# A change to a kernel

A Trainium2 kernel in raw Bass. Each change is traced through the code before it is run; then its result is given, and at the end why.

## The inputs

From the reference program:

~~~python
kernel_name = 'mk_adj_preln_d4_adj_r2_af1c97'
~~~

The reference program's inputs, by name, type and shape:

~~~text
x: float32 [1354, 256]
adj: float32 [1354, 1354]
L0_gnn_weight: float32 [256, 256]
L0_gnn_learnable_diag_1: float32 [256]
L0_gnn_bias: float32 [256]
L1_gnn_W_sa: float32 [256, 256]
L1_gnn_a_sa: float32 [1, 512]
L1_gnn_W_gcnb: float32 [256, 256]
L1_gnn_b_gcnb: float32 [256]
L1_gnn_Wa: float32 [1, 512]
L1_gnn_ba: float32 [1]
L1_gnn_Wb: float32 [1, 512]
L1_gnn_bb: float32 [1]
L2_gnn_W_stack: float32 [2, 256, 512]
L3_gnn_W1: float32 [256, 64]
L3_gnn_W2: float32 [64, 64]
L3_gnn_W3: float32 [256, 64]
L3_gnn_U1: float32 [2, 256, 256]
L3_gnn_U2: float32 [2, 256, 256]
L3_gnn_U3: float32 [2, 256, 256]
L3_gnn_gamma: float32 [256]
L3_gnn_beta: float32 [256]
~~~

## The kernel

This version passes the check below. Parts that the changes do not touch are left out, as marked.

~~~python
from contextlib import ExitStack
import concourse.bass as bass
from concourse import mybir
F32 = mybir.dt.float32
F32R = mybir.dt.float32r
U32 = mybir.dt.uint32
ALU = mybir.AluOpType
ACT = mybir.ActivationFunctionType
AX = mybir.AxisListType
P = 128
N = 1354
NT = -(-N // P)
NP = NT * P
D = 256
KB = D // P
BANK = 512
# ... lines 17 to 21 left out
PIECES = [(0, 4), (4, 8), (8, NT)]
BASE_BITS = 0x38000000
TOP_BIT = 26
SEARCH_BITS = 27
# ... lines 26 to 40 stand in the diff
        return
    eng.wait_ge(sem, value)
def pipeline(eng, *steps, peel=3, first=0, ring=2):
    def turn(t, place, static):
        for lag, step in steps:
# ... lines 46 to 57 left out
def later(step, first):
    def rest(t, place):
        if not isinstance(t, int) or t >= first:
            step(t, place)
    return rest
def each_tile(eng, step):
    with eng.Fori(0, NT, 1) as t:
        step(t)
def build(nc, x, adjT, w0, d0, b0, w_sa, a_sa, w_gc, b_gc, wa, ba, wb, bb, w_l2, w1, w2, w3, u1, u2, u3, gamma,
          beta, out):
    with ExitStack() as ctx:
        def sb(name, shape, dt=F32, at=ctx):
            return at.enter_context(nc.sbuf_tensor(name, shape, dt))
        def sem(name):
            return ctx.enter_context(nc.semaphore(name))
        X = sb("x_rows", [P, NT, D])
# ... lines 74 to 88 stand in the diff
        ident = sb("ident", [P, P])
        onezero = sb("onezero", [P, NT, 2])
        ticks = sb("ticks", [P, 40])
        bcast = sb("bcast", [P, D])
        stats = sb("stats", [P, NT, 6])
        mv = sb("mean_var", [P, NT, 2])
        var = sb("var_eps", [P, NT])
# ... lines 96 to 99 left out
        nmax, zsum, rz, rowsum, rrow, colsum, rcol = (small[:, k, :] for k in range(7))
        cut, mass, bits, cand, keep, zkept, rkept, target = (small[:, 7 + k, :] for k in range(8))
        den, rden, ra = (small[:, 15 + k, :] for k in range(3))
        nudged, relu_sum, sign_sum, upper, below, above, strict, ties, qlim, short, over, acc, open_, tied, bad = (
# ... lines 104 to 107 left out
        flags = sb("flags", [P, 3])
        real = sb("real_row", [P, 1])
        flag_i = sb("flag_int", [1, 3], U32)
# ... lines 111 to 117 left out
        raw = TMP[:, 0:KB * 520].rearrange("p (k n) -> p k n", k=KB)
# ... lines 119 to 121 left out
        with ExitStack() as scope:
            AT = sb("adj_t", [P, NT, NP], F32, scope)
# ... lines 124 to 132 left out
            with ExitStack() as s2:
                TH = sb("whs_t_hi", [P, 4, NP], F32R, s2)
                TL = sb("whs_t_lo", [P, 4, NP], F32R, s2)
# ... lines 136 to 147 stand in the diff
                TQH = sb("qk_t_hi", [P, 2, NP], F32R, s4)
                TQL = sb("qk_t_lo", [P, 2, NP], F32R, s4)
            with ExitStack() as s5:
# ... lines 151 to 156 left out
            VQH = sb("wqk_hi", [P, KB, D], F32R, scope)
# ... lines 158 to 163 left out
        SC = ctx.enter_context(nc.psum_tensor("scores", [P, 3 * BANK], F32))
        TP = ctx.enter_context(nc.psum_tensor("turned_ps", [P, 3 * BANK], F32))
        OUT = [ctx.enter_context(nc.psum_tensor(f"out{b}", [P, BANK], F32)) for b in range(2)]
        pbank = [[SC[:, 0:BANK], SC[:, BANK:2 * BANK], SC[:, 2 * BANK:]],
# ... lines 168 to 171 left out
        ld_adj, ld_small, ld_l1, ld_w, ld_late, stored = (sem(n) for n in (
            "ld_adj", "ld_small", "ld_l1", "ld_w", "ld_late", "stored"))
        consts = sem("consts")
        raw_ready = sem("raw_ready")
        w_hi, w_lo = sem("w_hi"), sem("w_lo")
        w12_t, w12_c, w12_m, w12_d = (sem(n) for n in ("w12_t", "w12_c", "w12_m", "w12_d"))
        var_ready, std_ready, norm_ready = sem("var_ready"), sem("std_ready"), sem("norm_ready")
        h_rows = sem("h_made")
        staged = sem("rows_staged")
        turned = sem("rows_turned")
        turn_hi, turn_lo = sem("turn_hi"), sem("turn_lo")
        projected = sem("projected")
        proj_hi, proj_read = sem("proj_hi"), sem("proj_read")
        strip_hi, strip_lo = sem("strip_hi"), sem("strip_lo")
        gathered, gather_read = sem("gathered"), sem("gather_read")
        q_staged, scored, maxed, exped = (sem(n) for n in ("q_staged", "scored", "maxed", "exped"))
        strip_turned, masked, kept = sem("strip_turned"), sem("masked"), sem("kept")
# ... lines 189 to 195 stand in the diff
        tie_step = {name: sem(f"tie_step_{name}") for name in KEEP}
        second_look = {name: sem(f"second_look_{name}") for name in KEEP}
        pads = sem("pads")
        col_sums = sem("col_sums")
        dve_done = sem("dve_done")
        fin, x_beta = sem("final_rows"), sem("x_plus_beta")
        dve_mid, dve_tail, dve_seq = (sem(n) for n in ("dve_mid", "dve_tail", "dve_seq"))
        fin_a = sem("final_scaled")
        block = ctx.enter_context(nc.Block())
        def w_rows(w):
            return w.rearrange("(k p) n -> p k n", p=P)
# ... lines 207 to 214 left out
                return t * P, P
            return None, 0
        def turned_products(t, r, banks):
# ... lines 218 to 223 stand in the diff
        def _(sp):
            for k, (t0, t1) in enumerate(PIECES):
                sp.dma_start(X[:, t0:t1, :],
                             x[t0 * P:t1 * P, :].rearrange("(t p) d -> p t d", p=P)).then_inc(ld_x[k], 16)
            sp.dma_start(d1[:, :], d0.rearrange("(k p) -> p k", p=P), allow_slow_non_contiguous=True).then_inc(ld_small, 16)
            sp.dma_start(bcast[:, :], b0.rearrange("(a n) -> a n", a=1).broadcast_to([P, D])).then_inc(ld_small, 16)
            sp.dma_start(raw[:, :, 0:D], w_rows(w0)).then_inc(ld_w, 16)
# ... lines 231 to 243 left out
            sp.wait_ge(turned, PJ["L1"] + NT)
            sp.dma_start(raw[:, :, 0:64], w_rows(w1)).then_inc(ld_w, 16)
            sp.dma_start(raw[0:64, 0, 64:128], w2).then_inc(ld_w, 16)
            sp.wait_ge(w12_m, 1)
            sp.dma_start(raw[:, :, 0:2 * D], w_rows(w_l2[0])).then_inc(ld_w, 16)
            sp.wait_ge(strip_lo, STR["L2a"] + NT)
            sp.wait_ge(strip_hi, STR["L2a"] + NT)
# ... lines 251 to 269 stand in the diff
                sp.dma_start(out[t0 * P:full * P, :].rearrange("(t p) d -> p t d", p=P),
                             Y[:, t0:full, :]).then_inc(stored, 16)
            sp.dma_start(out[full * P:N, :], Y[0:N - full * P, full, :]).then_inc(stored, 16)
# ... lines 273 to 280 stand in the diff
        def _(pool):
            pool.memset(ident[:, :], 0.0).then_inc(consts, 1)
            pool.memset(onezero[:, :, :], 0.0).then_inc(consts, 1)
# ... lines 284 to 286 left out
            pool.memset(onezero[:, :, 0:1], 1.0).then_inc(consts, 1)
            pool.memset(same_tile[:, :, 1:9], 1.0).then_inc(consts, 1)
            pool.memset(same_tile[:, :, 0:1], 0.0).then_inc(consts, 1)
            pool.affine_select(out=real[:, :], in_=onezero[:, 0, 1:2], compare_op=ALU.is_ge, fill=1.0,
                               base=-(N - (NT - 1) * P), pattern=[[0, 1]], channel_multiplier=1).then_inc(consts, 1)
            def lo_of_tmp(name, src):
                def step(t, b):
                    wait(pool, strip_hi, STR[name] + t + 1)
                    wait(pool, gathered, GA[name] + t - 1)
                    pool.tensor_tensor(SL[:, b, :, :], jrows(src[b]), SH[:, b, :, :].bitcast(F32),
                                       ALU.subtract).then_inc(strip_lo, 1)
                return step
            def stage_q(s0, kb, src_hi, src_lo, dst_hi, dst_lo):
                def step(t, b):
                    wait(pool, scored, s0 + t - 1)
                    pool.tensor_copy(dst_hi(b), src_hi[:, 0:kb, cols(t)])
                    pool.tensor_copy(dst_lo(b), src_lo[:, 0:kb, cols(t)]).then_inc(q_staged, 1)
# ... lines 304 to 306 left out
            def q_a(s0):
                return stage_q(s0, 1, TQH, TQL, lambda b: AQH[:, b:b + 1, :], lambda b: AQL[:, b:b + 1, :])
            for name in ("L2a", "L2b"):
# ... lines 310 to 319 stand in the diff
                pipeline(pool, (0, q_a(SCO[name])))
                if name == "A0":
                    pool.wait_ge(ld_late, 32)
# ... lines 323 to 325 left out
        def _(act):
            def split_w(name, dst, src):
                act.wait_ge(raw_ready, WPREP[name])
                act.activation(dst, src, ACT.Copy).then_inc(w_hi, 1)
# ... lines 330 to 333 left out
            def stage_norm(p0):
                def step(t, r):
                    wait(act, turned, p0 + t - 3)
                    act.activation(rows_in[:, r:r + 1, :], X[:, bass.ds(t, 1), :], ACT.Relu,
                                   bias=nmr[:, bass.ds(t, 1)], scale=rstd[:, bass.ds(t, 1)]).then_inc(staged, 1)
                return step
            def stage_copy(p0, src):
                def step(t, r):
                    wait(act, turned, p0 + t - 3)
                    act.activation(rows_in[:, r:r + 1, :], src[:, bass.ds(t, 1), :], ACT.Copy).then_inc(staged, 1)
                return step
            def turn(p0):
                def step(t, r):
                    wait(act, turned, p0 + t + 1)
                    wait(act, projected, p0 + t - 2 - r % 2)
                    act.activation(hT_H[:, :, r, :], turned_bank(r % 2), ACT.Copy).then_inc(turn_hi, 1)
                return step
            def evac(p0, *parts):
                def step(t, r):
                    wait(act, projected, p0 + t + 1)
                    ins = None
                    for part in parts:
                        done = part(t, r)
                        ins = ins if done is None else done
                    ins.then_inc(proj_hi, 1)
                return step
            def project_rows(p0, stage, *parts, peel=7, before=()):
                pipeline(act, (2, turn(p0)), (0, stage), *before, (4, evac(p0, *parts)), peel=peel, ring=RT)
            def turned_part(dst, banks):
                def part(t, r):
                    for c, n, src, which in turned_products(t, r, banks):
                        ins = act.activation(dst(c, n)[:, which, :], src, ACT.Copy)
                    return ins if turned_products(t, r, banks) else None
                return part
            def copy_part(dst, bank, c0, n, scale=None):
                def part(t, r):
                    b = r % 2
                    if scale is None:
                        return act.activation(dst(t), pbank[b][bank][:, c0:c0 + n], ACT.Copy)
# ... lines 373 to 383 stand in the diff
                    wait(act, gathered, GA[name] + t - 1)
                    act.activation(SH[:, b, :, :], jrows(src[b]), ACT.Copy).then_inc(strip_hi, 1)
                return step
            def exp_l2(s0):
                def step(t, b):
                    wait(act, maxed, s0 + t + 1)
                    wait(act, strip_turned, s0 + t - 1)
                    act.activation(expt[b][:, 0:N], SC[:, 0:N], ACT.Exp, bias=nmax[:, bass.ds(t, 1)],
                                   accum_out=zsum[:, bass.ds(t, 1)]).then_inc(exped, 1)
# ... lines 393 to 396 left out
            root("L0")
            act.wait_ge(w_lo, WPREP["L0"])
            project_rows(PJ["L0"], stage_norm(PJ["L0"]), copy_part(lambda t: F1[:, bass.ds(t, 1), 0:D], 0, D, D))
# ... lines 400 to 406 stand in the diff
            project_rows(
                PJ["L1"], stage_norm(PJ["L1"]), copy_part(lambda t: F1[:, bass.ds(t, 1), 0:D + 2], 0, 0, D + 2),
                copy_part(lambda t: SLB[:, cols(t)], 2, 0, P))
            act.wait_ge(projected, PJ["L1"] + NT)
            act.wait_ge(proj_read, PJ["L1"] + NT)
# ... lines 412 to 438 left out
            def norm_h(t, r=0):
                act.activation(H[:, bass.ds(t, 1), :], X[:, bass.ds(t, 1), :], ACT.Relu, bias=nmr[:, bass.ds(t, 1)],
                               scale=rstd[:, bass.ds(t, 1)]).then_inc(h_rows, 1)
            for name in ("L2a", "L2b"):
# ... lines 443 to 445 left out
                act.wait_ge(w_lo, WPREP[name])
                act.wait_ge(gathered, GA[name])
                project_rows(
                    PJ[name], stage_norm(PJ[name]) if name == "L2a" else stage_copy(PJ[name], H), copy_part(lambda t: FH[:, bass.ds(t, 1), 0:D], 0, 0, D),
                    turned_part(lambda c, n: TH[:, :, bass.ds(c, n)], 2),
                    before=[(1, norm_h)] if name == "L2a" else [])
                act.wait_ge(pads, 1)
# ... lines 453 to 480 stand in the diff
                    act.activation(E[:, bass.ds(t, 1), :], [SC, TP][b][:, 0:N], ACT.Exp, bias=nmax[:, bass.ds(t, 1)],
                                   accum_out=zsum[:, bass.ds(t, 1)]).then_inc(exped, 1)
                return step
            def coarse(name):
                out2 = UA[:, :, :].rearrange("p t d -> p (t d)")
                before = COARSE_BITS["A0"] if name == "A1" else 0
                with act.Fori(0, COARSE_BITS[name], 1) as i:
                    act.wait_ge(cand_ready, i + (before + 1))
                    for k in range(2 * ACT_TILES):
                        t = DVE_TILES + k // 2
                        if k >= 2:
                            act.wait_ge(act_step, i * (2 * ACT_TILES) + (before * 2 * ACT_TILES + k - 1))
                        act.activation(out2[:, (k % 2) * N:(k % 2 + 1) * N], E[:, t, :],
                                       [ACT.Relu, ACT.Sign][k % 2], bias=nudged[:, t:t + 1],
                                       accum_out=[relu_sum, sign_sum][k % 2][:, t:t + 1]).then_inc(act_step, 1)
            def strip_of_turned(name):
                def step(t, b):
                    wait(act, strip_turned, SCO[name] + t + 1)
# ... lines 499 to 506 stand in the diff
            act.wait_ge(gather_read, GA["A0"] + NT)
            act.wait_ge(w_lo, WPREP["L3a"])
            project_rows(
                PJ["L3a"], stage_copy(PJ["L3a"], UA), copy_part(lambda t: H[:, bass.ds(t, 1), :], 0, D, D),
# ... lines 511 to 516 stand in the diff
            act.activation(std[:, :], var[:, :], ACT.Sqrt).then_inc(std_ready, 1)
            act.wait_ge(norm_ready, NORM["end"])
            def last(t):
                act.activation(Y[:, bass.ds(t, 1), :], Y[:, bass.ds(t, 1), :], ACT.Identity,
                               bias=nmr[:, bass.ds(t, 1)], scale=rstd[:, bass.ds(t, 1)]).then_inc(fin_a, 1)
            each_tile(act, last)
        @block.tensor
        def _(pe):
# ... lines 525 to 535 left out
            def rows_times(r, dst, wh, wl, c0, n):
                terms = [(hT_H, wh), (hT_L, wh), (hT_H, wl)]
                for m, (left, right) in enumerate(terms):
                    for k in range(KB):
                        ins = pe.matmul(dst, left[:, k, r, :], right[:, k, c0:c0 + n], start=(m == 0 and k == 0),
                                        stop=(m == 2 and k == KB - 1))
                return ins
# ... lines 543 to 549 left out
            def turned_blocks(t, r, wh, wl, blocks):
                ins = None
                for k in range(blocks):
                    _, n = turned_width(t, r)
                    if n:
                        bank = pbank[r // 2][1 + k // 2]
# ... lines 556 to 558 left out
                def step(t, r):
                    wait(pe, turn_lo, p0 + t + 1)
                    wait(pe, turn_hi, p0 + t + 1)
                    wait(pe, proj_read, p0 + t - 1)
                    wait(pe, proj_hi, p0 + t - 1)
                    body(t, r).then_inc(projected, 1)
                return step
            def project_rows(p0, body, peel=7):
                pipeline(pe, (1, turn(p0)), (3, project(p0, body)), peel=peel, ring=RT)
            def gather(name, *groups):
# ... lines 569 to 579 left out
            def gather_adj(bank, features, t, n):
                for j in range(NT):
                    ins = pe.matmul(bank[:, 0:n], AT[:, j, cols(t)], features[:, j, 0:n], start=(j == 0),
                                    stop=(j == NT - 1))
                ins.then_inc(gathered, 1)
            def gather_l0(t, b):
                wait(pe, gather_read, GA["L0"] + t - 1)
                gather_adj(OUT[b], F1, t, D)
# ... lines 588 to 594 stand in the diff
                    pe.wait_ge(gather_read, GAL1A[t - 1])
                for j in range(NT):
                    ins = pe.matmul(OUT[1][:, 0:D + 1], jrows(l1_strip[t % 3])[:, j, :], F2[:, j, 0:D + 1],
                                    start=(j == 0), stop=(j == NT - 1))
                ins.then_inc(gathered, 1)
            def gather_whole(name):
                def step(t, b):
                    wait(pe, strip_hi, STR[name] + t + 1)
                    wait(pe, gather_read, GA[name] + t - 1)
                    for j in range(NT):
                        ins = pe.matmul(OUT[b][:, 0:D], KT[:, b, j, :], H[:, j, :], start=(j == 0), stop=(j == NT - 1))
                    ins.then_inc(gathered, 1)
# ... lines 607 to 619 left out
                def step(t, b):
                    wait(pe, exped, s0 + t + 1)
                    wait(pe, masked, m0 + t)
                    for j in range(NT):
                        ins = pe.transpose(TP[:, j * P:(j + 1) * P], expt[b][:, j * P:(j + 1) * P], ident[:, :])
                    ins.then_inc(strip_turned, 1)
# ... lines 626 to 637 left out
                def step(t, b):
                    wait(pe, kept, KEEP[name] + t + 1)
                    wait(pe, strip_hi, STR[name] + t - 1)
                    for j in range(NT):
                        ins = pe.transpose(turned_a[b][:, j, :], kept_t[b][:, j * P:(j + 1) * P], ident[:, :])
                    ins.then_inc(strip_turned, 1)
# ... lines 644 to 654 left out
            def proj_l1(t, r):
                bank = pbank[r % 2]
# ... lines 657 to 679 left out
            for name in ("L2a", "L2b"):
                pe.wait_ge(w_lo, WPREP[name])
                pe.wait_ge(w12_d, 1)
                pe.wait_ge(gather_read, GA[name])
                pe.wait_ge(masked, MSK[name])
                if name != "L2a":
                    pe.wait_ge(exped, SCO[name])
                project_rows(PJ[name], proj_l2)
# ... lines 688 to 706 stand in the diff
                return ins if both is None else both
            def proj_l3q(t, r):
                both = turned_blocks(t, r, VQH, VQL, 2)
                return both if both is not None else pe.transpose(pbank[r // 2][1][:, 0:P], ident[:, :], ident[:, :])
            project_rows(PJ["L3q"], proj_l3q)
            for name, pj in (("A0", "L3q"), ("A1", "L3a")):
# ... lines 713 to 722 stand in the diff
                    pe.wait_ge(gather_read, GA["A0"] + NT)
                    project_rows(PJ["L3a"], proj_l3a)
        @block.vector
        def _(dve):
            seq = [0]
            def then(ins):
                seq[0] += 1
                ins.then_inc(dve_seq, 1)
                dve.wait_ge(dve_seq, seq[0])
            base = {}
            def chain(s, per_tile):
                b0_ = base.get(id(s), 0)
                base[id(s)] = b0_ + NT * per_tile
                def link(t, k, ins):
                    ins.then_inc(s, 1)
                    dve.wait_ge(s, t * per_tile + (b0_ + k))
                return link
            def stat(t, src):
                return dve.bn_stats(stats[:, bass.ds(t, 1), :], src[:, bass.ds(t, 1), :])
            def norm_stats(name):
# ... lines 743 to 750 left out
            def split_w(name, dst, src, hi):
                dve.wait_ge(w_hi, WPREP[name])
                dve.tensor_tensor(dst, src, hi.bitcast(F32), ALU.subtract).then_inc(w_lo, 1)
            def turn(p0):
                def step(t, r):
                    wait(dve, turn_hi, p0 + t + 1)
                    wait(dve, projected, p0 + t - 2 - r % 2)
                    dve.tensor_tensor(hT_L[:, :, r, :], turned_bank(r % 2), hT_H[:, :, r, :].bitcast(F32),
                                      ALU.subtract).then_inc(turn_lo, 1)
# ... lines 760 to 764 left out
            def mark(s):
                tick().then_inc(s, 1)
            def evac(p0, body):
                def step(t, r):
                    wait(dve, projected, p0 + t + 1)
                    wait(dve, proj_hi, p0 + t + 1)
                    body(t, r).then_inc(proj_read, 1)
                return step
            def project_rows(p0, body, peel=7):
                pipeline(dve, (2, turn(p0)), (4, evac(p0, body)), peel=peel, ring=RT)
            def lo_of_turned(t, r, dst_lo, dst_hi, banks):
                ins = None
                for c, n, src, which in turned_products(t, r, banks):
                    ins = lo(dst_lo[:, which, bass.ds(c, n)], src, dst_hi[:, which, bass.ds(c, n)])
# ... lines 779 to 790 stand in the diff
                    body(t, b).then_inc(gather_read, 1)
                return step
            one = lambda a, t: a[:, bass.ds(t, 1)]
            row = lambda a, t, n=D: a[:, bass.ds(t, 1), 0:n]
# ... lines 795 to 857 left out
            def mask_l1(t):
                dve.wait_ge(e_raw, t + 1)
                e = jrows(l1_strip[t % 3])
                dve.scalar_tensor_tensor(out=e, in0=AT[:, :, cols(t)], scalar=0.0, in1=e, op0=ALU.not_equal,
                                         op1=ALU.mult).then_inc(masked, 1)
# ... lines 863 to 868 stand in the diff
                dve.wait_ge(gate_out, t + 1)
                dve.tensor_scalar(tab[:, t, :], tab[:, t, :], 1.0, None, ALU.add).then_inc(dve_tail, 1)
                dve.wait_ge(gathered, GAL1A[t])
                link_t(t, 2, dve.tensor_scalar(den[:, t:t + 1], OUT[1][:, D:D + 1], 1e-5, None, ALU.add))
                dve.tensor_tensor(den[:, t:t + 1], den[:, t:t + 1], tab[:, t, 0:1], ALU.mult).then_inc(dve_tail, 1)
# ... lines 874 to 878 left out
            def add_piece(k):
                t0, t1 = PIECES[k]
# ... lines 881 to 892 left out
            dve.wait_ge(ld_w, LD["L2a"])
            mark(raw_ready)
            split_w("L2a", WL[:, :, 0:2 * D], raw[:, :, 0:2 * D], WH[:, :, 0:2 * D])
            read_l1a(NT - 1)
            add_piece(0)
            add_piece(1)
# ... lines 899 to 904 stand in the diff
            ins.then_inc(pads, 1)
            mark(x_l1)
            for name in ("L2a", "L2b"):
                last = name == "L2b"
                if last:
                    dve.wait_ge(gather_read, GA["L2a"] + NT)
# ... lines 911 to 927 left out
                def read_l2(t, b):
# ... lines 929 to 934 left out
                    if last:
                        link2(t, 3, ins)
                        link2(t, 4, dve.tensor_tensor(row(X, t), row(X, t), row(H, t), ALU.add))
                        ins = stat(t, X)
# ... lines 939 to 993 stand in the diff
                return dve.memset(one(mass, t), 0.0) if both is None else both
            project_rows(PJ["L3q"], evac_l3q)
            dve.wait_ge(consts, 7)
            for name in ("A0", "A1"):
                def top_a(t, b):
                    wait(dve, scored, SCO[name] + t + 1)
# ... lines 1000 to 1007 left out
                def search(s, turns, base, own):
# ... lines 1009 to 1012 left out
                    def search_turn(i):
# ... lines 1014 to 1025 left out
                        first = done[0]
# ... lines 1027 to 1098 left out
                def mass_above(s, base, dst):
# ... lines 1100 to 1106 left out
                    dve.wait_ge(s, base + 4)
                    return base + 4
                def raise_flags(k, *rows):
                    for c, flag in enumerate(rows, k):
                        then(dve.tensor_tensor(flag[:, NT - 1:], flag[:, NT - 1:], real[:, :], ALU.mult))
                        then(dve.tensor_reduce(flags[:, c:c + 1], flag, AX.X, ALU.max))
# ... lines 1113 to 1119 stand in the diff
                seq[0] = look_below(dve_seq, seq[0])
                then(dve.tensor_tensor(open_, short, over, ALU.max))
                (unsettled,) = raise_flags(0, open_)
                with dve.If(unsettled >= 1):
# ... lines 1124 to 1181 left out
                then(tick())
                def keep_e(t, b):
                    wait(dve, strip_turned, SCO[name] + t - 1)
# ... lines 1185 to 1190 stand in the diff
                    wait(dve, kept, KEEP[name] + t + 1)
                    link_a(t, 1, dve.reciprocal(one(rkept, t), one(zkept, t)))
                    if name == "A0":
                        return dve.tensor_scalar(row(UA, t), OUT[b][:, 0:D], one(rkept, t), None, ALU.mult)
                    link_y(t, 1, dve.scalar_tensor_tensor(out=row(Y, t), in0=OUT[b][:, 0:D], scalar=one(rkept, t),
                                                          in1=row(Y, t), op0=ALU.mult, op1=ALU.add))
                    return stat(t, Y)
                pipeline(dve, (0, keep_e), (2, read(GA[name], read_a)),
# ... lines 1199 to 1204 stand in the diff
                    def evac_l3a(t, r):
                        b = r % 2
                        lo_of_turned(t, r, TQL, TQH, 1)
# ... lines 1208 to 1242 left out
~~~

## The check

Each version is built for the chip and then run in the instruction-level simulator with its race detector on. The run must end, and the outputs must be finite and agree with the reference within bounds. A version can fail by a data race, a semaphore race, a deadlock, NaN or inf, wrong values, a read of memory that it has not written, or a refusal by the build. The simulator fills memory that was never written with NaN and refuses most reads of bytes that still belong to an earlier tile. The race detector takes semaphore waits and drains, with what follows from them, as order. Queue order serves between TensorE's matmuls and transposes, except in the row-tile case below; on another engine it does not order a compute instruction's write after an earlier compute instruction's read, whatever the distance. It also counts as data races, when nothing orders them, two engines on one PSUM bank and 32-partition quadrant, reads included; two matmuls from different row tiles of one tiling mode into one bank and quadrant; and two Pool instructions in which different Q7 cores both read or both write the same 16 partitions, the cores being counted from each operand's start partition. A wait on an engine's compute instruction covers its earlier compute instructions. Most reads of SBUF or PSUM bytes last written under another tensor's name are refused, padding included.

## Change 1, to the kernel above

~~~diff
--- before.py
+++ after.py
@@ -26,15 +26,15 @@
 COARSE_BITS = {"A0": 5, "A1": 8}
 ACT_TILES = 4
 DVE_TILES = NT - ACT_TILES
-PJ = {name: NT * k for k, name in enumerate(["L0", "L1", "L2a", "L2b", "L3s", "L3q", "L3a"])}
-GA = {name: NT * k for k, name in enumerate(["L0", "L1b", "L1a", "L2a", "L2b", "L3s", "L3t", "A0", "A1"])}
-STR = {name: NT * k for k, name in enumerate(["L2a", "L2b", "L3s", "L3t", "A0", "A1"])}
+PJ = {name: NT * k for k, name in enumerate(["L0", "L1", "L2a", "L2b", "L3q", "L3a"])}
+GA = {name: NT * k for k, name in enumerate(["L0", "L1b", "L1a", "L2a", "L2b", "A0", "A1"])}
+STR = {name: NT * k for k, name in enumerate(["L2a", "L2b", "A0", "A1"])}
 GAL1A = [GA["L1b"] + 2 * t + 2 for t in range(NT)]
 GAL1B = [GA["L1b"] + 2 * t + 1 for t in range(NT)]
 SCO = {name: NT * k for k, name in enumerate(["L2a", "L2b", "A0", "A1"])}
 MSK = {name: NT * k for k, name in enumerate(["L1a", "L2a", "L2b"])}
 KEEP = {name: NT * k for k, name in enumerate(["A0", "A1"])}
-WPREP = {name: k + 1 for k, name in enumerate(["L0", "L1", "L1r", "L2a", "L2b", "L3s", "L3u", "L3q", "L3a"])}
+WPREP = {name: k + 1 for k, name in enumerate(["L0", "L1", "L1r", "L2a", "L2b", "L3q", "L3a"])}
 NORM = {name: k + 1 for k, name in enumerate(["L0", "L1", "L2", "L3", "end"])}
 def wait(eng, sem, value):
     if isinstance(value, int) and value <= 0:
@@ -74,15 +74,23 @@
         H = sb("h_rows", [P, NT, D])
         Y = sb("y_rows", [P, NT, D])
         with ExitStack() as whole:
-            F1 = sb("feat1", [P, NT, D + 2], F32, whole)
-            F2 = sb("feat2", [P, NT, D + 2], F32, whole)
+            F1 = sb("feat1", [P, NT, D + 3], F32, whole)
+            F2 = sb("feat2", [P, NT, D + 1], F32, whole)
+        with ExitStack() as whole:
+            FG = sb("feat_fb", [P, NT, 2 * D], F32, whole)
         FH = sb("feat_hi", [P, NT, D + 2], F32R)
         FL = sb("feat_lo", [P, NT, D + 2], F32R)
         with ExitStack() as whole:
             L1S = sb("e_strip", [P, 2, NP], F32, whole)
+            ADJ = sb("adj_strip", [P, 2, NT, P], F32, whole)
+        with ExitStack() as whole:
+            UR = sb("u_rows_fb", [P, 2, 2 * D], F32, whole)
+            UT = sb("u_turned_fb", [P, 2, 2 * KB, P], F32, whole)
         SH = sb("strip_hi_buf", [P, 2, NT, P], F32R)
         SL = sb("strip_lo_buf", [P, 2, NT, P], F32R)
         TMP = sb("tmp", [P, NP])
+        with ExitStack() as whole:
+            UW = sb("u_weights", [P, KB, 4 * D], F32, whole)
         WH = sb("w_hi_buf", [P, KB, 520], F32R)
         WL = sb("w_lo_buf", [P, KB, 520], F32R)
         W12 = sb("w12", [P, KB, 64])
@@ -136,12 +144,6 @@
                 QH = sb("q_hi", [P, 2, KB, P], F32R, s2)
                 QL = sb("q_lo", [P, 2, KB, P], F32R, s2)
                 vrow = sb("vrow", [P, D], F32, s2)
-            with ExitStack() as s3:
-                G2H = sb("feat3_hi", [P, NT, D], F32R, s3)
-                G2L = sb("feat3_lo", [P, NT, D], F32R, s3)
-                UG = sb("u_rows_l3", [P, NT, D], F32, s3)
-                VH = sb("v_hi", [P, KB, BANK], F32R, s3)
-                VL = sb("v_lo", [P, KB, BANK], F32R, s3)
         with ExitStack() as scope:
             E = sb("e_rows", [P, NT, N], F32, scope)
             with ExitStack() as s4:
@@ -189,7 +191,10 @@
         z_summed, scored_z, e_raw = sem("z_summed"), sem("lrelu_made"), sem("e_raw")
         gate_in, gate_out = sem("gate_in"), sem("gate_out")
         sig_out, x_l1 = sem("sig_out"), sem("x_l1")
-        adj_plus = sem("adj_plus")
+        ld_u, ld_strip = sem("ld_u"), sem("ld_strip")
+        s_gathered, s_rows, s_turned, s_copied, s_product, s_out = (sem(n) for n in (
+            "s_gathered", "s_rows", "s_turned", "s_copied", "s_product", "s_out"))
+        t_gathered, t_parts, t_summed, t_done = (sem(n) for n in ("t_gathered", "t_parts", "t_summed", "t_done"))
         cand_ready, act_step = sem("cand_ready"), sem("act_step")
         flag_ready, flag_sum = sem("flag_ready"), sem("flag_sum")
         general = {name: sem(f"general_{name}") for name in KEEP}
@@ -218,6 +223,12 @@
             c, n = turned_width(t, r)
             return [(c, n, pbank[r // 2][1 + k][:, 0:2 * n].rearrange("p (k i) -> p k i", k=2),
                      slice(2 * k, 2 * k + 2)) for k in range(banks if n else 0)]
+        def s_half(t):
+            bank = pbank[0][t // 2] if t < 6 else TP[:, (t // 2 - 3) * BANK:(t // 2 - 2) * BANK]
+            return bank[:, (t % 2) * D:(t % 2 + 1) * D]
+        s_z, s_f, s_g = OUT[1][:, 0:D], OUT[1][:, D:2 * D], TP[:, 2 * BANK + D:3 * BANK]
+        def t_bank(t):
+            return [SC, TP][t % 6 // 3][:, (t % 3) * BANK:(t % 3 + 1) * BANK]
         def cols(t):
             return bass.ds(t * P, P)
         @block.sync
@@ -251,19 +262,26 @@
             sp.dma_start(raw[:, :, 0:2 * D], w_rows(w_l2[1])).then_inc(ld_w, 16)
             sp.wait_ge(strip_lo, STR["L2b"] + NT)
             sp.wait_ge(strip_hi, STR["L2b"] + NT)
-            sp.dma_start(raw[:, :, 0:D], w_rows(u1[0])).then_inc(ld_w, 16)
-            sp.dma_start(raw[:, :, D:2 * D], w_rows(u2[0])).then_inc(ld_w, 16)
-            sp.wait_ge(w_hi, WPREP["L3s"])
-            sp.wait_ge(w_lo, WPREP["L3s"])
-            sp.dma_start(raw[:, :, 0:D], w_rows(u1[1])).then_inc(ld_w, 16)
-            sp.dma_start(raw[:, :, D:2 * D], w_rows(u2[1])).then_inc(ld_w, 16)
-            sp.wait_ge(gathered, GA["L3t"] + NT)
             sp.dma_start(raw[:, :, 128:192], w_rows(w3)).then_inc(ld_w, 16)
+            sp.wait_ge(projected, PJ["L2b"] + NT)
+            for c, u in enumerate([u1[0], u2[0], u1[1], u2[1]]):
+                sp.dma_start(UW[:, :, c * D:(c + 1) * D], w_rows(u)).then_inc(ld_u, 16)
+            sp.wait_ge(gather_read, GA["L2b"] + NT)
             sp.dma_start(gam[:, :], gamma.rearrange("(a n) -> a n", a=1).broadcast_to([P, D])).then_inc(ld_late, 16)
             sp.dma_start(bet[:, :], beta.rearrange("(a n) -> a n", a=1).broadcast_to([P, D])).then_inc(ld_late, 16)
+            def adj_strips(read, base):
+                for t in range(NT):
+                    if t >= 2:
+                        sp.wait_ge(read, t - 1)
+                    sp.dma_start(ADJ[:, t % 2, :, :], adjT[:, t * P:(t + 1) * P].rearrange("(j p) i -> p j i", p=P)
+                                 ).then_inc(ld_strip, 16)
+            sp.wait_ge(projected, PJ["L3q"] + NT)
+            adj_strips(s_gathered, 0)
             sp.wait_ge(strip_turned, SCO["A0"] + NT)
             sp.dma_start(raw[:, :, 0:D], w_rows(u3[0])).then_inc(ld_w, 16)
             sp.dma_start(raw[:, :, D:2 * D], w_rows(u3[1])).then_inc(ld_w, 16)
+            sp.wait_ge(projected, PJ["L3a"] + NT)
+            adj_strips(t_gathered, NT)
             for k, (t0, t1) in enumerate(PIECES):
                 sp.wait_ge(fin, k + 1)
                 full = min(t1, N // P)
@@ -273,8 +291,7 @@
             sp.wait_ge(stored, 16 * (len(PIECES) + 1))
         LD = {}
         n = 0
-        for name, count in (("L0", 1), ("L1", 6), ("L1r", 2), ("L2a", 1), ("L2b", 1), ("L3s", 2), ("L3u", 2),
-                            ("L3q", 1), ("L3a", 2)):
+        for name, count in (("L0", 1), ("L1", 6), ("L1r", 2), ("L2a", 1), ("L2b", 1), ("L3q", 1), ("L3a", 2)):
             n += 16 * count
             LD[name] = n
         @block.gpsimd
@@ -310,10 +327,6 @@
                 pool.wait_ge(proj_read, PJ[name] + NT)
                 pool.wait_ge(proj_hi, PJ[name] + NT)
                 pipeline(pool, (0, q_l2(SCO[name])), (2, lo_of_tmp(name, [TMP, TMP])))
-            pool.wait_ge(masked, MSK["L2b"] + NT)
-            for t in range(NT):
-                ins = pool.tensor_tensor(AT[:, t, t * P:(t + 1) * P], AT[:, t, t * P:(t + 1) * P], ident[:, :], ALU.add)
-            ins.then_inc(adj_plus, 1)
             for name, pj in (("A0", "L3q"), ("A1", "L3a")):
                 pool.wait_ge(proj_read, PJ[pj] + NT)
                 pool.wait_ge(proj_hi, PJ[pj] + NT)
@@ -373,11 +386,6 @@
                     return act.activation(dst(t), pbank[b][bank][:, c0:c0 + n], ACT.Copy,
                                           scale=scale[:, bass.ds(t, 1)])
                 return part
-            def hi_of_adj(name):
-                def step(t, b):
-                    wait(act, gathered, GA[name] + t - 1)
-                    act.activation(SH[:, b, :, :], AT[:, :, cols(t)], ACT.Copy).then_inc(strip_hi, 1)
-                return step
             def hi_of_tmp(name, src):
                 def step(t, b):
                     wait(act, masked, MSK[name] + t + 1)
@@ -400,7 +408,8 @@
             act.wait_ge(projected, PJ["L0"] + NT)
             split_w("L1", WH[:, :, 0:D + 6 + D], raw[:, :, 0:D + 6 + D])
             act.activation(WrH[:, :, :], wlr[:, :, 0:1].broadcast_to([P, KB, P]), ACT.Copy).then_inc(w_hi, 1)
-            act.activation(F2[:, :, D:D + 2], onezero[:, :, :], ACT.Copy)
+            act.activation(F2[:, :, D:D + 1], onezero[:, :, 0:1], ACT.Copy)
+            act.activation(F1[:, :, D + 2:D + 3], onezero[:, :, 0:1], ACT.Copy)
             act.wait_ge(gathered, GA["L0"] + NT)
             root("L1")
             act.wait_ge(w_lo, WPREP["L1r"])
@@ -453,28 +462,13 @@
                 act.wait_ge(projected, PJ[name] + NT)
                 pipeline(act, (0, exp_l2(SCO[name])), (1, hi_of_tmp(name, [TMP, TMP])))
             act.wait_ge(gathered, GA["L2b"] + NT)
-            act.wait_ge(adj_plus, 1)
-            for t in range(2):
-                hi_of_adj("L3s")(t, t)
+            act.wait_ge(gather_read, GA["L2b"] + NT)
+            split_w("L3q", VQH[:, :, :], raw[:, :, 0:D])
             root("L3")
-            each_tile(act, norm_h)
-            split_w("L3s", WH[:, :, 0:2 * D], raw[:, :, 0:2 * D])
-            pipeline(act, (0, hi_of_adj("L3s")), first=2)
-            split_w("L3u", VH[:, :, :], raw[:, :, 0:2 * D])
-            act.wait_ge(gather_read, GA["L3s"] + NT)
-            act.wait_ge(gate_in, NT + 1)
-            act.wait_ge(w_lo, WPREP["L3u"])
-            project_rows(
-                PJ["L3s"], stage_copy(PJ["L3s"], UG), copy_part(lambda t: FH[:, bass.ds(t, 1), 0:D], 1, 0, D, rrow),
-                copy_part(lambda t: G2H[:, bass.ds(t, 1), :], 1, D, D, rcol))
-            act.wait_ge(projected, PJ["L3s"] + NT)
-            pipeline(act, (0, hi_of_adj("L3t")))
-            split_w("L3q", VQH[:, :, :], raw[:, :, 0:D])
-            act.wait_ge(gather_read, GA["L3t"] + NT)
             act.wait_ge(w_lo, WPREP["L3q"])
             project_rows(
-                PJ["L3q"], stage_copy(PJ["L3q"], H), lambda t, r: act.activation(relu_sum[:, bass.ds(t, 1)], var[:, bass.ds(t, 1)], ACT.Copy),
-                turned_part(lambda c, n: TQH[:, :, bass.ds(c, n)], 1))
+                PJ["L3q"], stage_norm(PJ["L3q"]), lambda t, r: act.activation(relu_sum[:, bass.ds(t, 1)], var[:, bass.ds(t, 1)], ACT.Copy),
+                turned_part(lambda c, n: TQH[:, :, bass.ds(c, n)], 1), before=[(1, norm_h)])
             def exp_a(s0):
                 def step(t, b):
                     wait(act, maxed, s0 + t + 1)
@@ -499,8 +493,43 @@
                     wait(act, gathered, GA[name] + t - 1)
                     act.activation(KT[:, b, :, :], turned_a[b], ACT.Copy).then_inc(strip_hi, 1)
                 return step
+            def s_scaled(t):
+                act.wait_ge(s_gathered, t + 1)
+                if t >= 2:
+                    act.wait_ge(s_turned, t - 1)
+                act.activation(UR[:, t % 2, 0:D], s_half(t), ACT.Copy, scale=rrow[:, t:t + 1])
+                act.activation(UR[:, t % 2, D:2 * D], s_half(t), ACT.Copy, scale=rcol[:, t:t + 1]).then_inc(s_rows, 1)
+            def s_copy(t):
+                act.wait_ge(s_turned, t + 1)
+                if t >= 2:
+                    act.wait_ge(s_product, 3 * (t - 1))
+                act.activation(UT[:, t % 2, :, :], OUT[0][:, :].rearrange("p (k i) -> p k i", k=2 * KB),
+                               ACT.Copy).then_inc(s_copied, 1)
+            def s_outs(t):
+                for k, (dst, src) in enumerate([(Y[:, t, :], s_z), (FG[:, t, 0:D], s_f), (FG[:, t, D:2 * D], s_g)]):
+                    act.wait_ge(s_product, 3 * t + k + 1)
+                    act.activation(dst, src, ACT.Copy).then_inc(s_out, 1)
+            def t_scaled(t):
+                act.wait_ge(t_gathered, t + 1)
+                if t >= 2:
+                    act.wait_ge(t_summed, t - 1)
+                act.activation(UR[:, t % 2, 0:D], t_bank(t)[:, 0:D], ACT.Copy, scale=rrow[:, t:t + 1])
+                act.activation(UR[:, t % 2, D:2 * D], t_bank(t)[:, D:2 * D], ACT.Copy,
+                               scale=rcol[:, t:t + 1]).then_inc(t_parts, 1)
+            def t_out(t):
+                act.wait_ge(t_summed, t + 1)
+                act.activation(Y[:, t, :], OUT[0][:, (t % 2) * D:(t % 2 + 1) * D], ACT.Copy).then_inc(t_done, 1)
             pipeline(act, (0, exp_a(SCO["A0"])))
             coarse("A0")
+            s_scaled(0)
+            s_scaled(1)
+            s_copy(0)
+            for t in range(NT):
+                if t + 2 < NT:
+                    s_scaled(t + 2)
+                if t + 1 < NT:
+                    s_copy(t + 1)
+                s_outs(t)
             act.wait_ge(projected, PJ["L3q"] + NT)
             pipeline(act, (0, strip_of_turned("A0")))
             split_w("L3a", WH[:, :, 0:2 * D], raw[:, :, 0:2 * D])
@@ -511,6 +540,12 @@
                 turned_part(lambda c, n: TQH[:, :, bass.ds(c, n)], 1))
             pipeline(act, (0, exp_a(SCO["A1"])))
             coarse("A1")
+            t_scaled(0)
+            t_scaled(1)
+            for t in range(NT):
+                t_out(t)
+                if t + 2 < NT:
+                    t_scaled(t + 2)
             act.wait_ge(projected, PJ["L3a"] + NT)
             pipeline(act, (0, strip_of_turned("A1")))
             act.wait_ge(var_ready, NORM["end"])
@@ -588,7 +623,7 @@
             def gather_l1b(t):
                 if t >= 1:
                     pe.wait_ge(gather_read, GAL1B[t - 1])
-                gather_adj(OUT[0], F1, t, D + 2)
+                gather_adj(OUT[0], F1, t, D + 3)
             def gather_l1a(t):
                 pe.wait_ge(masked, t + 1)
                 if t >= 1:
@@ -688,19 +723,52 @@
                 pe.wait_ge(proj_read, PJ[name] + NT)
                 pe.wait_ge(proj_hi, PJ[name] + NT)
                 pipeline(pe, (0, scores_l2(SCO[name])), (1, turn_l2(SCO[name], MSK[name])), (2, gather(name, one)))
-            pe.wait_ge(adj_plus, 2)
-            pipeline(pe, (0, gather("L3s", (0, FH, FL, D + 2))))
-            pe.wait_ge(w_lo, WPREP["L3u"])
-            pe.wait_ge(gather_read, GA["L3s"] + NT)
-            def proj_l3s(t, r):
-                rows_times(r, pbank[r % 2][0], WH, WL, 0, 2 * D)
-                return rows_times(r, pbank[r % 2][1], VH, VL, 0, 2 * D)
-            project_rows(PJ["L3s"], proj_l3s)
-            pe.wait_ge(proj_read, PJ["L3s"] + NT)
-            pe.wait_ge(proj_hi, PJ["L3s"] + NT)
-            pipeline(pe, (0, gather("L3t", one, (D, G2H, G2L, D))))
+            def gather_s(t):
+                pe.wait_ge(ld_strip, 16 * (t + 1))
+                for j in range(NT):
+                    pe.matmul(s_half(t), ADJ[:, t % 2, j, :], H[:, j, :], start=(j == 0), stop=False)
+                pe.matmul(s_half(t), ident[:, :], H[:, t, :], start=False, stop=True).then_inc(s_gathered, 1)
+            def turn_s(t):
+                pe.wait_ge(s_rows, t + 1)
+                if t >= 1:
+                    pe.wait_ge(s_copied, t)
+                for k in range(2 * KB):
+                    ins = pe.transpose(OUT[0][:, k * P:(k + 1) * P], UR[:, t % 2, k * P:(k + 1) * P], ident[:, :])
+                ins.then_inc(s_turned, 1)
+            def project_s(t):
+                pe.wait_ge(s_copied, t + 1)
+                for c, (dst, sides) in enumerate([(s_z, (0, 1)), (s_f, (0,)), (s_g, (1,))]):
+                    if t >= 1:
+                        pe.wait_ge(s_out, 3 * t - 2 + c)
+                    for n, (side, k) in enumerate((side, k) for side in sides for k in range(KB)):
+                        block = side if c == 0 else c + 1
+                        ins = pe.matmul(dst, UT[:, t % 2, KB * side + k, :], UW[:, k, block * D:(block + 1) * D],
+                                        start=(n == 0), stop=(c > 0 and k == KB - 1))
+                    if c == 0:
+                        ins = pe.matmul(dst, ident[:, :], H[:, t, :], start=False, stop=True)
+                    ins.then_inc(s_product, 1)
+            def gather_t(t):
+                pe.wait_ge(ld_strip, 16 * (NT + t + 1))
+                if t >= 6:
+                    pe.wait_ge(t_parts, t - 5)
+                for j in range(NT):
+                    pe.matmul(t_bank(t), ADJ[:, t % 2, j, :], FG[:, j, :], start=(j == 0), stop=False)
+                pe.matmul(t_bank(t), ident[:, :], FG[:, t, :], start=False, stop=True).then_inc(t_gathered, 1)
+            def sum_t(t):
+                pe.wait_ge(t_parts, t + 1)
+                if t >= 2:
+                    pe.wait_ge(t_done, t - 1)
+                acc = OUT[0][:, (t % 2) * D:(t % 2 + 1) * D]
+                pe.matmul(acc, ident[:, :], UR[:, t % 2, 0:D], start=True, stop=False)
+                pe.matmul(acc, ident[:, :], UR[:, t % 2, D:2 * D], start=False, stop=False)
+                pe.matmul(acc, ident[:, :], Y[:, t, :], start=False, stop=True).then_inc(t_summed, 1)
+            def raised(name, k):
+                c0, c1 = [(0, 1), (1, 3)][k]
+                pe.wait_ge(flag_ready, 2 * (name == "A1") + k + 1)
+                pe.matmul(OUT[1][0:1, c0:c1], onezero[:, 0, 0:1], flags[:, c0:c1], start=True,
+                          stop=True).then_inc(flag_sum, 1)
             pe.wait_ge(w_lo, WPREP["L3q"])
-            pe.wait_ge(gather_read, GA["L3t"] + NT)
+            pe.wait_ge(gather_read, GA["L2b"] + NT)
             def proj_l3a(t, r):
                 ins = rows_times(r, pbank[r % 2][0], WH, WL, 0, 2 * D)
                 both = turned_blocks(t, r, VQH, VQL, 2)
@@ -713,10 +781,31 @@
                 pe.wait_ge(proj_read, PJ[pj] + NT)
                 pe.wait_ge(proj_hi, PJ[pj] + NT)
                 pipeline(pe, (0, scores_a(SCO[name])))
-                for k, (c0, c1) in enumerate([(0, 1), (1, 3)]):
-                    pe.wait_ge(flag_ready, 2 * (name == "A1") + k + 1)
-                    pe.matmul(OUT[0][0:1, c0:c1], onezero[:, 0, 0:1], flags[:, c0:c1], start=True,
-                              stop=True).then_inc(flag_sum, 1)
+                pe.wait_ge(exped, SCO[name] + NT)
+                if name == "A0":
+                    pe.wait_ge(h_rows, 2 * NT)
+                    for t in range(NT):
+                        gather_s(t)
+                    pe.wait_ge(ld_u, 16 * 4)
+                    turn_s(0)
+                    for t in range(NT):
+                        if t + 1 < NT:
+                            turn_s(t + 1)
+                        project_s(t)
+                    pe.wait_ge(s_out, 3 * NT)
+                    raised(name, 0)
+                    raised(name, 1)
+                else:
+                    for t in range(6):
+                        gather_t(t)
+                    for t in range(NT):
+                        if t + 6 < NT:
+                            gather_t(t + 6)
+                        sum_t(t)
+                        if t == 2:
+                            raised(name, 0)
+                    raised(name, 1)
+                    pe.wait_ge(t_done, NT)
                 pipeline(pe, (0, turn_a(name)), (1, gather_whole(name)))
                 if name == "A0":
                     pe.wait_ge(w_lo, WPREP["L3a"])
@@ -779,12 +868,6 @@
                 return ins
             def lo(dst, src, hi):
                 return dve.tensor_tensor(dst, src, hi.bitcast(F32), ALU.subtract)
-            def lo_of_adj(name):
-                def step(t, b):
-                    wait(dve, strip_hi, STR[name] + t + 1)
-                    wait(dve, gathered, GA[name] + t - 1)
-                    lo(SL[:, b, :, :], AT[:, :, cols(t)], SH[:, b, :, :]).then_inc(strip_lo, 1)
-                return step
             def read(g0, body):
                 def step(t, b):
                     wait(dve, gathered, g0 + t + 1)
@@ -863,6 +946,7 @@
             def read_l1b(t):
                 dve.wait_ge(gathered, GAL1B[t])
                 dve.tensor_tensor(tab[:, t, :], OUT[0][:, D:D + 2], vab[:, t, 0:2], ALU.add).then_inc(gate_in, 1)
+                dve.tensor_copy(rowsum[:, t:t + 1], OUT[0][:, D + 2:D + 3])
                 dve.tensor_tensor(U1B[:, t, :], OUT[0][:, 0:D], bgc[:, :], ALU.add).then_inc(gather_read, 1)
             link_t = chain(dve_tail, 5)
             def read_l1a(t):
@@ -899,6 +983,8 @@
             add_piece(2)
             mark(dve_done)
             dve.wait_ge(dve_done, 1)
+            then(dve.tensor_scalar(rowsum, rowsum, 1.0, 1e-12, ALU.add, ALU.max))
+            then(dve.reciprocal(rrow, rowsum))
             norm_stats("L2")
             for b in range(2):
                 ins = dve.memset(expt[b][:, N:NP], 0.0)
@@ -939,55 +1025,11 @@
                     return ins
                 pipeline(dve, (0, top), (1, mask), (2, read(GA[name], read_l2)))
             dve.wait_ge(gather_read, GA["L2b"] + NT)
-            norm_stats("L3")
-            dve.tensor_copy(FH[:, :, D:D + 2], onezero[:, :, :])
-            dve.tensor_scalar(FL[:, :, D:D + 2], onezero[:, :, :], 0.0, None, ALU.mult)
-            dve.wait_ge(ld_w, LD["L3s"])
-            mark(raw_ready)
-            for t in range(2):
-                lo_of_adj("L3s")(t, t)
-            for t0, t1 in PIECES:
-                dve.wait_ge(h_rows, NT + t1)
-                then(dve.tensor_copy(FH[:, t0:t1, 0:D], H[:, t0:t1, :]))
-                then(lo(FL[:, t0:t1, 0:D], H[:, t0:t1, :], FH[:, t0:t1, 0:D]))
-            mark(adj_plus)
-            split_w("L3s", WL[:, :, 0:2 * D], raw[:, :, 0:2 * D], WH[:, :, 0:2 * D])
-            def read_l3s(t, b):
-                dve.tensor_copy(one(rowsum, t), OUT[b][:, D:D + 1])
-                return dve.tensor_copy(row(UG, t), OUT[b][:, 0:D])
-            pipeline(dve, (0, later(lo_of_adj("L3s"), 2)), (1, read(GA["L3s"], read_l3s)))
-            dve.wait_ge(ld_w, LD["L3u"])
-            mark(raw_ready)
-            dve.wait_ge(gather_read, GA["L3s"] + NT)
-            then(dve.tensor_scalar(rowsum, rowsum, 1e-12, None, ALU.max))
-            dve.reciprocal(rrow, rowsum).then_inc(gate_in, 1)
-            dve.wait_ge(gate_in, NT + 1)
-            split_w("L3u", VL[:, :, :], raw[:, :, 0:2 * D], VH[:, :, :])
-            link_s = chain(dve_tail, 1)
-            def evac_l3s(t, r):
-                b = r % 2
-                dve.scalar_tensor_tensor(out=row(FL, t), in0=pbank[b][1][:, 0:D], scalar=one(rrow, t),
-                                         in1=row(FH, t).bitcast(F32), op0=ALU.mult, op1=ALU.subtract)
-                dve.scalar_tensor_tensor(out=row(G2L, t), in0=pbank[b][1][:, D:2 * D], scalar=one(rcol, t),
-                                         in1=row(G2H, t).bitcast(F32), op0=ALU.mult, op1=ALU.subtract)
-                link_s(t, 1, dve.scalar_tensor_tensor(out=row(Y, t), in0=pbank[b][0][:, 0:D], scalar=one(rrow, t),
-                                                      in1=row(H, t), op0=ALU.mult, op1=ALU.add))
-                return dve.scalar_tensor_tensor(out=row(Y, t), in0=pbank[b][0][:, D:2 * D], scalar=one(rcol, t),
-                                                in1=row(Y, t), op0=ALU.mult, op1=ALU.add)
-            project_rows(PJ["L3s"], evac_l3s)
-            dve.wait_ge(proj_read, PJ["L3s"] + NT)
-            link_t3 = chain(dve_tail, 1)
-            def read_l3t(t, b):
-                link_t3(t, 1, dve.scalar_tensor_tensor(out=row(Y, t), in0=OUT[b][:, 0:D], scalar=one(rrow, t),
-                                                       in1=row(Y, t), op0=ALU.mult, op1=ALU.add))
-                return dve.scalar_tensor_tensor(out=row(Y, t), in0=OUT[b][:, D:2 * D], scalar=one(rcol, t),
-                                                in1=row(Y, t), op0=ALU.mult, op1=ALU.add)
-            pipeline(dve, (0, lo_of_adj("L3t")), (1, read(GA["L3t"], read_l3t)))
-            dve.wait_ge(gather_read, GA["L3t"] + NT)
             dve.wait_ge(ld_w, LD["L3q"])
             dve.tensor_copy(raw[:, :, 0:64], W12[:, :, :])
             dve.memset(raw[:, :, 64:128], 0.0)
             dve.memset(raw[:, :, 192:256], 0.0).then_inc(raw_ready, 1)
+            norm_stats("L3")
             split_w("L3q", VQL[:, :, :], raw[:, :, 0:D], VQH[:, :, :])
             def evac_l3q(t, r):
                 both = lo_of_turned(t, r, TQL, TQH, 1)
@@ -1113,7 +1155,7 @@
                     mark(flag_ready)
                     m = len(rows)
                     dve.wait_ge(flag_sum, 2 * n + min(k, 1) + 1)
-                    then(dve.tensor_copy(flag_i[:, k:k + m], OUT[0][0:1, k:k + m]))
+                    then(dve.tensor_copy(flag_i[:, k:k + m], OUT[1][0:1, k:k + m]))
                     return [dve.value_load(flag_i[0:1, c:c + 1], min_val=0, max_val=P) for c in range(k, k + m)]
                 then(dve.memset(tied, 0.0))
                 then(dve.memset(bad, 0.0))
@@ -1185,6 +1227,8 @@
                     dve.scalar_tensor_tensor(out=kept_t[b][:, 0:N], in0=E[:, bass.ds(t, 1), :], scalar=one(upper, t),
                                              in1=E[:, bass.ds(t, 1), :], op0=ALU.is_ge, op1=ALU.mult,
                                              accum_out=one(zkept, t)).then_inc(kept, 1)
+                if name == "A1":
+                    dve.wait_ge(t_done, NT)
                 link_a = chain(dve_tail, 1)
                 link_y = chain(dve_mid, 1) if name == "A1" else None
                 def read_a(t, b):
@@ -1199,6 +1243,7 @@
                          peel=NT)
                 dve.wait_ge(gather_read, GA[name] + NT)
                 if name == "A0":
+                    dve.wait_ge(s_out, 3 * NT)
                     dve.wait_ge(ld_w, LD["L3a"])
                     mark(raw_ready)
                     split_w("L3a", WL[:, :, 0:2 * D], raw[:, :, 0:2 * D], WH[:, :, 0:2 * D])
~~~

### Trace

1. The hunks in order.
- Tables: PJ, GA, STR and WPREP lose L3s, L3t and L3u. WPREP now gives L3q = 6 and L3a = 7.
- Buffers: F1 becomes D+3 wide and F2 D+1. FG, ADJ, UR, UT and UW are added in scopes that close at once. G2H, G2L, UG, VH and VL go.
- Semaphores: adj_plus goes; ld_u, ld_strip, six `s_*` and four `t_*` arrive.
- Helpers: s_half, s_z, s_f, s_g and t_bank place products in SC, TP and OUT.
- SP: w3 loads earlier, UW loads once, and two runs of adj_strips are added. LD loses L3s and L3u.
- Pool: the diagonal add into AT goes.
- ACT: hi_of_adj and the L3s/L3t work go, L3q stages through stage_norm, and s_scaled, s_copy, s_outs, t_scaled and t_out are added.
- PE: gather_l1b takes D+3 columns; gather_s, turn_s, project_s, gather_t and sum_t are added; flag sums move to OUT[1].
- DVE: rowsum comes from column D+2 of OUT[0], L3s/L3t go, and waits on s_out and t_done are added.

2. Space and overlays. NT = 11 and NP = 1408. F1 + F2 is 11*(259+257)*4 = 22704 bytes, the same as FH + FL at 11*(258+258)*4. FG takes 11*512*4 = 22528 over them. L1S takes 11264 bytes, so it lies on SH, and ADJ's 11264 lie on SL. UR (4096) and UT (4096) start where SH starts and end at 8192, below ADJ. UW takes 2*1024*4 = 8192 against WH + WL = 8320, so W12 is not reached. The new buffers do not overlap each other.

3. Are the old owners finished? UW is loaded after `sp.wait_ge(projected, PJ["L2b"] + NT)`, and PE is the last printed reader of WH and WL before it. ADJ and UR come after `projected` of L3q at NT, which follows every L2b gather from SH and SL and L3q's own use of them. FG is written even later. ACT writes VQH after `act.wait_ge(gather_read, GA["L2b"] + NT)`, when L2b's reads of TH and TL have ended. These reuses are ordered.

4. Counts on the weight path. raw_ready, w_hi and w_lo should reach 6 at L3q. DVE raises raw_ready on the last memset before norm_stats("L3"); ACT runs split_w("L3q") before root("L3"); DVE's own split follows. No cycle is visible there. LD["L3q"] = 16*(1+6+2+1+1+1) = 192, which is every ld_w load up to w3, and u3 is issued only after strip_turned of A0. That wait covers all outstanding increments.

5. H and X. norm_h runs at lag 1 inside L3q, so h_rows reaches 2*NT = 22, the value PE waits for. Pool's later X + beta sits behind `proj_hi` of L3q at NT, after all ACT norm steps. The L1 row sum gets its ones from `F1[:, :, D + 2:D + 3]`, written before L1's gather; adding 1.0 replaces the diagonal. rcol is not printed in full.

6. The strip loads. The lines are `if t >= 2: sp.wait_ge(read, t - 1)` and a DMA with `.then_inc(ld_strip, 16)`. For t = 0 and t = 1 nothing is waited on, so both DMAs are in flight and both raise ld_strip. PE's first wait is `pe.wait_ge(ld_strip, 16 * (t + 1))`, which is 16. Which increments can make up that 16? Strip 0 may supply all of them, or strip 1 some or all.

The Trainium skill's DMA page says that completion is not FIFO per issuing engine, and that with two DMAs in flight on one semaphore a wait for 16*(k+1) can pass before DMA k has landed. It asks for one semaphore per slot in flight. A middle trip: strip 5 is issued once s_gathered is 4, with strip 4 possibly still in flight, while gather_s(4) waits for 80. Increments of 5 can complete 80 before 4 has landed. At t = 10 the wait is 176, the total of the first run, so only that one is unambiguous. The second run repeats the pattern from 192.

7. Can another wait close this? Before gather_s(0), PE waits on exped and `h_rows >= 22`. Neither follows from the landing of strip 0. SP's wait on projected L3q orders both issues after older work, not the two completions against each other. The wait at 16 is thus open to different increments, and the ADJ[:, 0] read is not ordered after its load. By contrast ld_u is waited for at 64, its total, and is clean; X's loads have `ld_x[k]` one per piece.

8. PSUM in the gathers. s_half(0) and s_half(1) are the two halves of SC bank 0. s_gathered = 1 lets ACT's s_scaled(0) read the first half; does anything hold gather_s(1), which writes the second half? It waits only for ld_strip. ACT's search usually delays the read, but no semaphore orders the two. The PSUM page guards by bank and quadrant, so disjoint columns do not help. This is a second fault.

9. PSUM in the products. s_z and s_f are both in OUT[1]. At t = 0, c = 0 raises s_product to 1 and PE goes on to write s_f with no wait, while ACT copies s_z. At t = 5, c = 1 waits for s_out 14, which is tile 4's s_f read, and ACT's s_z read of tile 5 is again free to overlap. At t = 10 the value is 29 with the same gap. sum_t has it too: sum_t(1) writes OUT[0] columns 256:512 while t_out(0) may read 0:256. Tile 10's half shares TP bank 2 with s_g as well.

10. Remaining places. turn_s(t) overwrites OUT[0] only after s_copied reaches t, and UR slot reuse waits on s_turned. UT reuse waits on s_product 3*(t-1). t_bank(6) reuses SC bank 0 after t_parts 1, whole banks each. The flag sums of A0 follow s_out 33, and DVE needs them before kept; s_outs do not depend on DVE's later steps, beyond ACT's search that DVE feeds first. In A1, raised(name, 0) comes after sum_t(2), whose needs ACT meets after coarse. No cycle shows. Accumulation groups sharing a bank are closed before the next start, so the cleared bits do no harm. Operands are legal: fp32 in PSUM, ACT, PE and DVE only.

11. Weighing. Two faults stand: ld_strip shared by strips in flight, and bank sharing between PE and ACT with no order. Both hold on every schedule as missing order. The ld_strip wait at gather_s(0) precedes any product ACT could read, so it is met first. The forecast is a semaphore race there, with a PSUM bank race as the close alternative should DMAs of one queue be counted in order.

Verdict before the run: it fails with a semaphore race (chance of passing: 5 in 100).

### Result

The version read memory that it had not written, or went out of bounds.

~~~text
RuntimeError: Attempt to read data for sbuf tensor feat2 (id: 10) accessed memory that's potentially conflicting with
  - strip_hi_buf (line 70, 
~~~

## Trying a fix

The message, cut after "line 70,", says a read of feat2 touched bytes that strip_hi_buf owns. Step 2 added raw sizes and found 22704 on both sides. If each tensor is padded by itself to 32 bytes, which is likely, F1's 11396 becomes 11424, so F2's 11308 end at 22732; FH and FL take 11360 each, so SH starts at 22720. The last 12 bytes of F2, columns 254 to 256 of tile 10, then lie in SH. `F1 = sb("feat1", [P, NT, D + 3], F32, whole)` set it off: both pairs were 258 wide before. A repair must keep both widths yet end by 22720. One tensor holding both views pads once, 22704 to 22720, and adds no space; widening FH would. The other printed overlays, FG, ADJ, UR, UT and UW, are multiples of 128 bytes and fit.

~~~diff
--- before.py
+++ after.py
@@ -75,6 +75,7 @@
         Y = sb("y_rows", [P, NT, D])
         with ExitStack() as whole:
-            F1 = sb("feat1", [P, NT, D + 3], F32, whole)
-            F2 = sb("feat2", [P, NT, D + 1], F32, whole)
+            F12 = sb("feat12", [P, NT * (2 * D + 4)], F32, whole)
+            F1 = F12[:, 0:NT * (D + 3)].rearrange("p (t n) -> p t n", t=NT)
+            F2 = F12[:, NT * (D + 3):NT * (2 * D + 4)].rearrange("p (t n) -> p t n", t=NT)
         with ExitStack() as whole:
             FG = sb("feat_fb", [P, NT, 2 * D], F32, whole)
~~~

F1 now covers bytes 0 to 11396 and F2 bytes 11396 to 22704 of one tensor, below SH at 22720, and later addresses stay as they were. The new risk is a left-out use that needs a tensor handle where a view now stands. The heavier risk is what the refusal hid: the shared ld_strip count of step 6 and the PSUM banks of steps 8 and 9. A semaphore race at ld_strip is the likelier result. Chance of passing: 12 in 100.

The patched version failed with a semaphore race.

~~~text
SemaphoreRace: PE (I-4320) waits for semaphore $147 ld_strip >= 16, which can be met by SP (I-100) (incremented it to 16) and also by SP (I-101) (incremented it to 32): on hardware the wait may pass after either.
~~~

### A second try, on top of the first

The first fault is gone: F2 no longer reaches strip_hi_buf, and step 6's fault now shows. PE's wait for ld_strip >= 16 can be met by SP's I-100 or I-101, strips 0 and 1, issued with no wait between them. One semaphore per slot is a repair. Slot 0 counts six strips in the first run and slot 1 five; each next strip of a slot follows the gather that waited for its last one. The same missing order stands in PSUM, steps 8 and 9: PE writes one part of a bank while ACT may read another. So s_scaled waits for both halves, s_outs for all three products, project_s for the last tile's copies and, because tile 10 shares TP bank 2 with s_g, for s_rows; sum_t waits for t_out of the tile before.

~~~diff
--- before.py
+++ after.py
@@ -193,5 +193,5 @@
         gate_in, gate_out = sem("gate_in"), sem("gate_out")
         sig_out, x_l1 = sem("sig_out"), sem("x_l1")
-        ld_u, ld_strip = sem("ld_u"), sem("ld_strip")
+        ld_u, ld_strip = sem("ld_u"), [sem(f"ld_strip{b}") for b in range(2)]
         s_gathered, s_rows, s_turned, s_copied, s_product, s_out = (sem(n) for n in (
             "s_gathered", "s_rows", "s_turned", "s_copied", "s_product", "s_out"))
@@ -276,5 +276,5 @@
                         sp.wait_ge(read, t - 1)
                     sp.dma_start(ADJ[:, t % 2, :, :], adjT[:, t * P:(t + 1) * P].rearrange("(j p) i -> p j i", p=P)
-                                 ).then_inc(ld_strip, 16)
+                                 ).then_inc(ld_strip[t % 2], 16)
             sp.wait_ge(projected, PJ["L3q"] + NT)
             adj_strips(s_gathered, 0)
@@ -496,5 +496,5 @@
                 return step
             def s_scaled(t):
-                act.wait_ge(s_gathered, t + 1)
+                act.wait_ge(s_gathered, min(t + 2 - t % 2, NT))
                 if t >= 2:
                     act.wait_ge(s_turned, t - 1)
@@ -509,5 +509,5 @@
             def s_outs(t):
                 for k, (dst, src) in enumerate([(Y[:, t, :], s_z), (FG[:, t, 0:D], s_f), (FG[:, t, D:2 * D], s_g)]):
-                    act.wait_ge(s_product, 3 * t + k + 1)
+                    act.wait_ge(s_product, 3 * t + 3)
                     act.activation(dst, src, ACT.Copy).then_inc(s_out, 1)
             def t_scaled(t):
@@ -726,5 +726,5 @@
                 pipeline(pe, (0, scores_l2(SCO[name])), (1, turn_l2(SCO[name], MSK[name])), (2, gather(name, one)))
             def gather_s(t):
-                pe.wait_ge(ld_strip, 16 * (t + 1))
+                pe.wait_ge(ld_strip[t % 2], 16 * (t // 2 + 1))
                 for j in range(NT):
                     pe.matmul(s_half(t), ADJ[:, t % 2, j, :], H[:, j, :], start=(j == 0), stop=False)
@@ -739,7 +739,8 @@
             def project_s(t):
                 pe.wait_ge(s_copied, t + 1)
+                pe.wait_ge(s_rows, min(t + 3, NT))
                 for c, (dst, sides) in enumerate([(s_z, (0, 1)), (s_f, (0,)), (s_g, (1,))]):
-                    if t >= 1:
-                        pe.wait_ge(s_out, 3 * t - 2 + c)
+                    if t >= 1 and c == 0:
+                        pe.wait_ge(s_out, 3 * t)
                     for n, (side, k) in enumerate((side, k) for side in sides for k in range(KB)):
                         block = side if c == 0 else c + 1
@@ -750,5 +751,5 @@
                     ins.then_inc(s_product, 1)
             def gather_t(t):
-                pe.wait_ge(ld_strip, 16 * (NT + t + 1))
+                pe.wait_ge(ld_strip[t % 2], 16 * ((NT + 1 - t % 2) // 2 + t // 2 + 1))
                 if t >= 6:
                     pe.wait_ge(t_parts, t - 5)
@@ -758,6 +759,6 @@
             def sum_t(t):
                 pe.wait_ge(t_parts, t + 1)
-                if t >= 2:
-                    pe.wait_ge(t_done, t - 1)
+                if t >= 1:
+                    pe.wait_ge(t_done, t)
                 acc = OUT[0][:, (t % 2) * D:(t % 2 + 1) * D]
                 pe.matmul(acc, ident[:, :], UR[:, t % 2, 0:D], start=True, stop=False)
~~~

Each slot has at most one load in flight, so its count names one strip; the second run starts at 96 and 80. Every printed PSUM bank of the new products now passes whole between PE and ACT. The added waits make no cycle: s_scaled(t+2) needs only turn_s(t), and t_out(t-1) only sum_t(t-1). The risk left is in unprinted lines, such as where rcol is made, and in overlays whose order was not checked by a run that far. Chance of passing: 62 in 100.

The patched version passed the check.

The pass confirms the cures for both reported faults; the patched version was not run on a chip. The PSUM waits were not tested alone, no run reported that race, and holding the copies of `s_z` and `s_f` for `s_g` in another bank is more order than needed. Two words are wrong: try 1's "must" (moving `SH` up would also cure), and try 2's "needs only turn_s(t)", since `s_scaled` also waits for `s_gathered`. The 32-byte padding was a guess.

## Why change 1 failed

The rule is in the check: most reads of bytes last written under another tensor's name are refused. Before the change `F1`, `F2`, `FH` and `FL` were all `D + 2` wide, so the rounded pairs were equal and `F2` ended where `FL` did. The reader is likely `gather_l1a`; the strip definitions are left out. It is physical sharing, so a chip would likely read `strip_hi_buf` data in place of tile 10's ones, which feed `den` (not run).

The second fault falls under the rule for a count: an increment that a wait did not count, but that could help to meet it in place of a counted one, is safe only when it is ordered after the wait, or after the increments that the wait counted. Strip 1's increments were ordered after neither, since SP issued strip 1 with no wait after strip 0. A chip could then gather from strip 0 before it had landed (not run).

The trace in hindsight. Step 2 went wrong: it found the pairs "the same". Its last sentence, "The new buffers do not overlap each other", holds for the added buffers but leaves out the resized `F1` and `F2`. Equal raw totals were taken as equal ends, and `F2` was never compared with its neighbours `SH` and `L1S`. None of 11396, 11308 and 11352 is a multiple of 32, so rounding each tensor can separate the pairs. Step 3 asked only about buffers reused after L2b and missed `F2` in L1.

Step 11 ranked the strip loads first, although L1 runs long before them. Steps 6 and 7 hold: the second run reported that race at PE's wait for 16.

Steps 8 and 9 stand on the PSUM page's rule of bank and quadrant; no run reported them. The patched version orders those accesses and passed, which does not test each wait alone.

To carry over. When a change redistributes widths between tensors overlaid on others, compute each start and end with every tensor rounded separately, and compare the last end with the next live buffer; equal raw totals prove nothing.
